# A change to a kernel

A Trainium2 kernel in Tile for eight cores. Each change is traced through the code before it is run; then its result is given, and at the end why.

## The inputs

From the reference program:

~~~python
kernel_name = 'mk_vit_tower_cls_d1_tok_img256_3e24b0'
~~~

The reference program's inputs, by name, type and shape, before any split over the cores:

~~~text
x: bfloat16 [32, 256, 64, 64]
cls_tok: bfloat16 [1, 1, 256]
L0_tok_ln_q_w: bfloat16 [256]
L0_tok_ln_q_b: bfloat16 [256]
L0_tok_Wq: bfloat16 [256, 256]
L0_tok_ln_kv_w: bfloat16 [256]
L0_tok_ln_kv_b: bfloat16 [256]
L0_tok_Wkv: bfloat16 [512, 256]
L0_tok_proj_w: bfloat16 [256, 256]
L0_tok_proj_b: bfloat16 [256]
L0_attn_W_ih: bfloat16 [256, 256]
L0_attn_W_hh: bfloat16 [256, 256]
L0_attn_b_ih: bfloat16 [256]
L0_attn_b_hh: bfloat16 [256]
L0_ffn_router_w: bfloat16 [8, 256]
L0_ffn_w1: bfloat16 [8, 256, 256]
L0_ffn_b1: bfloat16 [8, 256]
L0_ffn_w2: bfloat16 [8, 256, 256]
L0_ffn_b2: bfloat16 [8, 256]
~~~

## The kernel

This version passes the check below. Parts that the changes do not touch are left out, as marked.

~~~python
import ml_dtypes
import heapq
import re
import numpy as np
import concourse.bass as bass
import concourse.tile as tile
from concourse import mybir
AF = mybir.ActivationFunctionType
OP = mybir.AluOpType
AX = mybir.AxisListType
F32 = mybir.dt.float32
BF = mybir.dt.bfloat16
NG = 8
BIG = 1.0e30
def input_shard_spec():
    return {"x": (None, None, ("core_a", "core_b", "hbm"), None)}
def _consts():
    tok = np.arange(128)
    k, sy, px2, sx = tok // 32, (tok // 8) % 4, (tok // 4) % 2, tok % 4
    row = np.arange(128)
    p2 = (row // 8) % 2
    ident = np.eye(128)
# ... lines 23 to 34 left out
    def parse(t):
        out = []
        for g in re.findall(r"\([^)]*\)|\S+", t):
            out.append(g[1:-1].split() if g[0] == "(" else [g])
        return out
# ... lines 40 to 56 left out
    def __init__(self, make, shape, dt, space, tag, bufs):
        self.make, self.shape, self.dt, self.space, self.tag, self.bufs = make, list(shape), dt, space, tag, bufs
        self.real = None
        self.hist = []
        self.ops = []
        self.last_pe = None
        self.left = 0
        self.end = 0.0
    def __getitem__(self, k):
        n = int(np.prod(self.shape[1:]))
        return View(self, (), 0, self.shape[0], np.arange(n, dtype=np.int32).reshape([1] + self.shape[1:]))[k]
class View:
    def __init__(self, t, chain, p0, p1, ix):
        self.t, self.chain, self.p0, self.p1, self.ix = t, chain, p0, p1, ix
    def _sub(self, step, ix, p0=None, p1=None):
        return View(self.t, self.chain + (step,), self.p0 if p0 is None else p0, self.p1 if p1 is None else p1, ix)
    def __getitem__(self, k):
        kt = k if isinstance(k, tuple) else (k,)
        p0, p1, _ = kt[0].indices(self.p1 - self.p0)
        return self._sub(("ix", k), self.ix[(slice(None),) + kt[1:]], self.p0 + p0, self.p0 + p1)
    def rearrange(self, pat, **kw):
        return self._sub(("re", pat, kw), _rearr(self.ix, pat, kw))
    def unsqueeze(self, d):
        return self._sub(("un", d), np.expand_dims(self.ix, d))
    def broadcast_to(self, shape):
        return self._sub(("br", shape), np.broadcast_to(self.ix, [1] + list(shape[1:])))
    def resolve(self):
        r = self.t.real
        for st in self.chain:
            if st[0] == "ix":
                r = r[st[1]]
            elif st[0] == "re":
                r = r.rearrange(st[1], **st[2])
            elif st[0] == "un":
                r = r.unsqueeze(st[1])
            else:
                r = r.broadcast_to(st[1])
        return r
    @property
    def n(self):
        return int(np.prod(self.ix.shape[1:]))
    def box(self):
        return (self.p0, self.p1, int(self.ix.min()), int(self.ix.max()))
class Op:
    __slots__ = ("alts", "fn", "reads", "writes", "preds", "succ", "prio", "cnt", "ready", "eng", "start", "end", "seq", "allocs", "tiles", "bias", "defer", "weak", "wsucc", "key")
XLAT = 0.2
SELF = {"DVE": 0.13, "Pool": 0.1, "ACT": 0.15, "PE": 0.0}
WT = {"DVE": 1.6, "ACT": 1.3, "Pool": 1.0}
PERIOD = 14.0
ADJ = {}
CAPS = {"a": 2, "b": 3, "c": 3, "d": 3, "e": 2, "y": 1}
def _cost(eng, meth, out, ins, kw):
    n = max([out.n] + [v.n for v in ins]) if out is not None else 0
    if eng == "PE":
        return max(0.027, out.n / 1950.0 + 0.002) if out.n > 1 else 0.008
    psum = any(v.t.space == "ps" for v in ins + [out])
    half = all(v.t.dt == BF for v in ins + [out])
# ... lines 114 to 136 left out
class PeClock:
    TICK, OFF, ENTRY = 3.41333, 8.6, 3060.0
    def __init__(self):
        self.cols, self.st = {}, {}
    def state(self, k):
        if k not in self.st:
            s = 0
            if k > 0 and self.cols.get(k - 1, 0.0) >= self.ENTRY:
                s = min(2, self.state(k - 1) + 1)
            self.st[k] = s
        return self.st[k]
    def tick(self, t):
        return int((t + self.OFF) / self.TICK)
    def dur(self, t, n):
        return max(0.027, n * (0.8333, 0.4167, 0.5128)[self.state(self.tick(t))] / 1e3)
    def add(self, t, w):
        k = self.tick(t)
        self.cols[k] = self.cols.get(k, 0.0) + w
class Rec:
    fill = None
    def __init__(self):
        self.ops = []
        self.grp = 0.0
        self.age = 0.0
    def add(self, alts, fn, reads, writes, pe=False, bias=0.0):
        o = Op()
        o.alts, o.fn, o.reads, o.writes = alts, fn, reads, writes
        o.weak = set()
        o.preds, o.succ, o.allocs, o.seq, o.bias = set(), [], [], len(self.ops), bias - self.grp
        for vs, w in ((reads, False), (writes, True)):
            for v in vs:
                b = v.box() if v.t.space != "ps" else (0, 128, 0, 1 << 20)
# ... lines 169 to 196 left out
    def schedule(self):
        for o in self.ops:
            for p in sorted(o.preds, key=lambda q: q.seq):
                p.succ.append(o)
            o.wsucc = []
        for o in self.ops:
            for p in sorted(o.weak, key=lambda q: q.seq):
                p.wsucc.append(o)
        return self.attempt(PERIOD)
    def fillers(self, clk, t, until, banks, order):
        until -= 0.06
        while t < until:
            if clk.cols.get(clk.tick(t), 0.0) > clk.ENTRY + 300.0:
                t = (clk.tick(t) + 1) * clk.TICK - clk.OFF + 0.001
                continue
            can = [(0.0 if b is None else b.end, k) for k, b in enumerate(banks) if b is None or b.left == 0]
            can = [c for c in can if c[0] + XLAT <= t or getattr(banks[c[1]], 'junk', False)]
            if not can:
                t += 0.1
                continue
            k = max(can)[1]
            room = until - t
            n = next((m for m in (256, 128) if clk.dur(t, m) <= room), None)
# ... lines 220 to 224 left out
            if new:
                v = self.fill()
                v.bank, v.left, v.junk = k, 0, True
            v.end = t + d
            banks[k] = v
            o = Op()
            o.allocs, o.preds, o.reads, o.writes, o.seq, o.ready = [v] if new else [], set(), [], [v[:]], -1, t
            o.eng, o.start, o.end = "PE", t, t + d
            fn = self.junk(v, n)
            clk.add(t + d, n)
            order.append((o, ("PE", d, 0.0, fn)))
            t += d
    def attempt(self, period):
# ... lines 238 to 240 left out
        for o in reversed(ops):
            c = min(a[1] + abs(a[2]) for a in o.alts)
            o.prio = c + max((s.prio + (SELF.get(s.alts[0][0], 0.0) if s.alts[0][0] == o.alts[0][0] else XLAT) for s in o.succ), default=0.0)
        tiles = {}
        for o in ops:
# ... lines 246 to 249 left out
        for t in tiles.values():
            t.left, t.end = len(t.ops), 0.0
        ring, blocked, free = {}, {}, {}
        pend, avail = {}, {}
        order = []
        dma = 1.0
        nall = {}
        clk = PeClock()
# ... lines 258 to 267 left out
        def push(o):
            for a in o.alts:
                heapq.heappush(pend.setdefault(a[0], []), (o.ready, o.seq, o))
        def slot_ready(o):
            r = o.ready
            for t in o.allocs:
                if t.tag is None:
                    continue
                if t.space == "ps":
# ... lines 277 to 282 left out
                    if (used >= CAPS[tg] or (used == CAPS[tg] - 1 and t.age > first)
                            or nfree == 0 or (nfree == 1 and t.age > oldest)):
                        blocked.setdefault("ps", []).append(o)
                        return None
                    r = max(r, min(0.0 if b is None else b.end + XLAT for b in banks if b is None or b.left == 0))
                    continue
                q = ring[t.tag]
# ... lines 290 to 293 left out
                if k >= t.bufs:
                    old = q[k - t.bufs]
                    if old.left:
                        blocked.setdefault(t.tag, []).append(o)
                        return None
                    r = max(r, old.end + XLAT)
            return r
        def done(o):
            return o.eng is not None
# ... lines 303 to 307 left out
        while left:
            best = None
            for e in ("PE", "ACT", "DVE", "Pool", "SP"):
                f = free.get(e, 0.0)
                av, pe = avail.setdefault(e, []), pend.setdefault(e, [])
# ... lines 313 to 318 left out
                elif pe:
                    c = max(f, pe[0][0])
                else:
                    continue
                if best is None or c < best[0]:
                    best = (c, e)
            if best is None:
                raise RuntimeError("schedule stuck: " + str([(t.tag[2], t.age) for t in banks if t is not None and t.left]) + str({k: min((x.age for x in v), default=None) for k, v in waiting.items()}) + str(live) + str(sorted({(o.allocs[0].tag[2], o.allocs[0].age) for o in blocked.get("ps", ())})) + str([(k[2], nall[k], ring[k][nall[k]].age, ring[k][nall[k]].ops[0].cnt, [x.left for x in ring[k][max(0, nall[k] - 3):nall[k]]]) for k in blocked if k != "ps"]) + str({k: len(v) for k, v in blocked.items()}))
            c, e = best
            while pend[e] and pend[e][0][0] <= c:
# ... lines 329 to 332 left out
            while avail[e]:
# ... lines 334 to 337 left out
                if r is None:
                    continue
                if r > max(c, o.ready) + 1e-9:
                    o.ready = r
                    if r > c:
# ... lines 343 to 345 left out
                break
            if picked is None:
                continue
            o = picked
            alt = next(a for a in o.alts if a[0] == e)
            if len(o.alts) > 1 and o.defer < 4:
                fin, be = min((max(free.get(a[0], 0.0), c) + WT[a[0]] * a[1], a[0]) for a in o.alts)
                if be != e:
                    o.defer += 1
                    heapq.heappush(pend[e], (max(free.get(be, 0.0), c) + 0.1, o.seq, o))
                    continue
            o.eng, o.start = e, max(c, o.ready)
            dur = alt[1]
            if e == "PE":
                if self.fill is not None:
                    self.fillers(clk, free.get("PE", 0.6), o.start, banks, order)
                dur = clk.dur(o.start, alt[4])
                clk.add(o.start + dur, alt[5])
            free[e] = o.start + dur
            o.end = o.start + dur + alt[2]
            if alt[2] < 0:
                dma = max(dma, o.start + alt[1] + 1.3) - alt[2]
                o.end = dma + 1.0
            order.append((o, alt))
            left -= 1
            wake = False
            for t in o.allocs:
                if t.space == "ps":
                    waiting[t.tag[2]].remove(t)
                    live[t.tag[2]] += 1
                    t.bank = min((0.0 if b is None else b.end, k) for k, b in enumerate(banks) if b is None or b.left == 0)[1]
                    banks[t.bank] = t
                    wake = True
                elif t.tag is not None:
                    nall[t.tag] += 1
                    for b in blocked.pop(t.tag, ()):
                        if not done(b):
                            push(b)
            for t in o.tiles:
                t.left -= 1
                t.end = max(t.end, o.end)
                if t.left == 0 and t.space == "ps":
                    live[t.tag[2]] -= 1
                    wake = True
                if t.left == 0 and t.tag in blocked:
                    for b in blocked.pop(t.tag):
# ... lines 392 to 397 left out
            for s in o.wsucc:
                s.ready = max(s.ready, o.start)
                s.cnt -= 1
                if s.cnt == 0:
                    push(s)
            for s in o.succ:
                s.ready = max(s.ready, o.start + dur + SELF[e] if s.alts[0][0] == e and len(s.alts) == 1 and e != "SP" else o.end + XLAT)
                s.cnt -= 1
                if s.cnt == 0:
                    push(s)
        return order
class Eng:
    def __init__(self, rec, name, real):
        self.rec, self.name, self.real = rec, name, real
    def __getattr__(self, meth):
        def call(*args, **kw):
            args = [a[:] if isinstance(a, VTile) else a for a in args]
            out = kw.get("out", args[0] if args else None)
            outs = [v for v in (out, kw.get("accum_out")) if isinstance(v, View)]
            rd = [v for v in list(args) + list(kw.values()) if isinstance(v, View) and v is not out and v is not kw.get("accum_out")]
            real = self.real
            def fn():
                f = getattr(real, meth)
                a2 = [a.resolve() if isinstance(a, View) else a for a in args]
                k2 = {k: (v.resolve() if isinstance(v, View) else v) for k, v in kw.items()}
                return f(*a2, **k2)
            if meth == "dma_start":
                v = out if isinstance(out, View) else rd[0]
                nb = v.n * (v.p1 - v.p0) * (2 if v.t.dt == BF else 4)
                alts = [(self.name, 0.6 if self.name == "SP" else 0.1, -(nb / 300e3 + 0.1), fn)]
            else:
                kc = dict(kw)
                kc["_pos"] = args[1:] and [a for a in args if isinstance(a, OP)]
                alts = [(self.name, _cost(self.name, meth, out, rd, kc), 0.0, fn)]
                if self.name == "PE":
                    alts = [alts[0] + (out.n, out.n * (rd[0].p1 - rd[0].p0) / 128.0)]
            return self.rec.add(alts, fn, rd, outs, pe=self.name == "PE")
        return call
class Any:
    def __init__(self, *engs):
        self.engs = engs
    def _put(self, out, in_, how):
        alts = []
        for e in self.engs:
            meth, args, kw = how(e)
            def fn(e=e, meth=meth, args=args, kw=kw):
                a2 = [a.resolve() if isinstance(a, View) else a for a in args]
                return getattr(e.real, meth)(*a2, **kw)
            alts.append((e.name, _cost(e.name, meth, out, [in_], kw), 0.0, fn))
        return self.engs[0].rec.add(alts, alts[0][3], [in_], [out])
    def copy(self, out, in_):
        return self._put(out, in_, lambda e: ("copy" if e.name == "ACT" else "tensor_copy", (out, in_), {}))
    def mult(self, out, a, b):
        alts = []
        for e in self.engs:
            def fn(e=e):
                return e.real.tensor_tensor(out.resolve(), a.resolve(), b.resolve(), OP.mult)
            alts.append((e.name, _cost(e.name, "tensor_tensor", out, [a, b], {}), 0.0, fn))
        return self.engs[0].rec.add(alts, alts[0][3], [a, b], [out])
    def square(self, out, in_):
        return self._put(out, in_, lambda e: ("activation", (out, in_, AF.Square), {}) if e.name == "ACT" else ("tensor_tensor", (out, in_, in_, OP.mult), {}))
class Pool:
    def __init__(self, rec, pool, space, bufs):
        self.pool, self.space, self.bufs = pool, space, bufs
    def tile(self, shape, dt, name=None, tag=None, bufs=None):
        b = bufs or self.bufs
        tg = tag or name
        def make():
            if self.space == "ps":
                return self.pool.tile(shape, dt, name=f"bank{v.bank}", tag=f"bank{v.bank}", bufs=1)
            kw = {"name": name}
            if tag:
                kw["tag"] = tag
            if self.space != "dr":
                kw["bufs"] = b
            return self.pool.tile(shape, dt, **kw)
        v = VTile(make, shape, dt, self.space, (self.space, id(self.pool), tg), b)
        v.name = tg
        return v
def kernel(tc, ins, outs):
    nc = tc.nc
    out = outs[0]
    rec = Rec()
    V, S, G, PE = Eng(rec, "DVE", nc.vector), Eng(rec, "ACT", nc.scalar), Eng(rec, "Pool", nc.gpsimd), Eng(rec, "PE", nc.tensor)
    SP = Eng(rec, "SP", nc.sync)
    AD = Any(S, V)
    ADP = Any(G, S, V)
    DP = Any(V, G)
    x = ins["x"]
    carr = _consts()
    NCST = carr.shape[1]
    cdram = nc.inline_tensor(carr)
    from contextlib import ExitStack
    with ExitStack() as es:
        const = Pool(rec, es.enter_context(tc.sbuf_pool(name="const", bufs=1)), "sb", 1)
        wrk = Pool(rec, es.enter_context(tc.sbuf_pool(name="wrk", bufs=2)), "sb", 2)
        sml = Pool(rec, es.enter_context(tc.sbuf_pool(name="sml", bufs=3)), "sb", 3)
        ps = Pool(rec, es.enter_context(tc.psum_pool(name="ps", bufs=1)), "ps", 1)
        dr = Pool(rec, es.enter_context(tc.tile_pool(name="dr", bufs=2, space=bass.MemoryType.DRAM)), "dr", 2)
        NB = {k: 1 for k in CAPS}
        def mm_ps(shape, dt=F32, tag="c"):
            return ps.tile(shape, dt, name="p_" + tag, tag=tag, bufs=NB[tag])
        cst = const.tile([128, NCST], BF, name="cst")
        warm = const.tile([128, 256], BF, name="warm")
        def junk(v, n):
            return lambda: nc.tensor.matmul(v.real[:, 0:n], warm.real[:, 0:128], warm.real[:, 0:n], start=True, stop=True)
        rec.fill = lambda: ps.tile([128, 256], F32, name="p_w", tag="w")
        rec.junk = junk
        rec.grp = -4.0
        V.memset(warm[:], 0.0)
        rec.grp = -3.0
        SP.dma_start(cst[:], cdram[:, :])
        ident = cst[:, 0:128]
        poolm = cst[:, 128:136]
        sel = [cst[:, 136:200], cst[:, 200:264]]
        sel_any = cst[:, 264:328]
        hmask = cst[:, 328:332]
        ones2 = cst[:, 332:460]
        pm = cst[:, 460:462]
        mc = cst[:, 462:470]
        xg = [None] * NG
        def load_x(g):
            rec.grp = rec.age = float(g)
            xg[g] = wrk.tile([128, 2, 4, 512], BF, name="x", bufs=2)
            for ch in range(2):
                src = x[4 * g:4 * g + 4, ch * 128:(ch + 1) * 128, :, :].rearrange("i c r w -> c i (r w)")
                op = SP.dma_start(xg[g][:, ch, :, :], src)
            return op
        nat = wrk.tile([128, 16, 256], BF, name="nat", tag="every2", bufs=1)
        free = [0]
        def bload(name, eng):
            if name == "L0_tok_proj_b":
                t = const.tile([128, 256], BF, name="b_" + name)[:]
            else:
                t = nat[:, free[0], :]
                free[0] += 1
            eng.dma_start(t, ins[name][:].unsqueeze(0).broadcast_to([128, 256]))
            return t
        def wload(name, a, eng):
            t = nat[:, free[0]:free[0] + a, :]
            free[0] += a
            eng.dma_start(t, ins[name][:, :].rearrange("(a p) c -> p a c", p=128))
            return t
        load_x(0)
        rec.grp = -1.0
        wq_n = wload("L0_tok_Wq", 2, S)
        lqw = bload("L0_tok_ln_q_w", S)
# ... lines 545 to 549 left out
        load_x(1)
        rec.grp = 0.3
        clsb = const.tile([32, 256], BF, name="clsb")
        SP.dma_start(clsb[:], ins["cls_tok"][:, :, :].rearrange("a b c -> (a b) c").broadcast_to([32, 256]))
        wih_n = wload("L0_attn_W_ih", 2, SP)
        whh_n = wload("L0_attn_W_hh", 2, SP)
        brow = const.tile([128, 256], BF, name="brow")
        G.memset(brow[:], 0.0)
        SP.dma_start(brow[0:1, :], ins["L0_attn_b_ih"][:].unsqueeze(0))
        SP.dma_start(brow[1:2, :], ins["L0_attn_b_hh"][:].unsqueeze(0))
        pj_n = wload("L0_tok_proj_w", 2, SP)
        rw_n = const.tile([8, 256], BF, name="rw_n")
        SP.dma_start(rw_n[:], ins["L0_ffn_router_w"][:, :])
        b1_n = const.tile([8, 256], BF, name="b1_n")
        SP.dma_start(b1_n[:], ins["L0_ffn_b1"][:, :])
        load_x(2)
        rec.grp = 3.0
        b2p = const.tile([128, 256], BF, name="b2p")
        G.memset(b2p[:], 0.0)
        SP.dma_start(b2p[0:8, :], ins["L0_ffn_b2"][:, :])
        w1 = const.tile([128, 8, 2, 256], BF, name="w1")
        w2 = const.tile([128, 8, 2, 256], BF, name="w2")
        late = [SP.dma_start(w1[:].rearrange("p e a f -> p (e a) f"), ins["L0_ffn_w1"][:, :, :].rearrange("e (a p) f -> p (e a) f", p=128)),
                SP.dma_start(w2[:].rearrange("p e a f -> p (e a) f"), ins["L0_ffn_w2"][:, :, :].rearrange("e (a p) f -> p (e a) f", p=128))
]
        for g in range(3, NG):
            op = load_x(g)
            if g == 3:
                for o in late:
                    rec.ops.remove(o)
                    rec.ops.append(o)
                    o.weak.add(op)
        neghalf = const.tile([128, 16], F32, name="neghalf")
        V.memset(neghalf[:], -0.5)
        onescol = const.tile([128, 1], BF, name="onescol")
        V.memset(onescol[:], 1.0 / 256)
        rec.grp = rec.age = -1.0
        def fold(dst, src, w_b, scale):
            t = wrk.tile([128, 256], F32, name="fold_t", tag="res2", bufs=2)
            s = sml.tile([128, 1], F32, name="fold_s")
            V.scalar_tensor_tensor(t[:], src, 1.0, w_b, OP.mult, OP.mult, accum_out=s[:])
            V.tensor_scalar(s[:], s[:], -1.0 / 256, None, OP.mult)
            V.tensor_scalar(dst, t[:], s[:], scale, OP.add, OP.mult)
        def bias_col(dst, src, b_b, scale):
            t = wrk.tile([128, 256], F32, name="fold_t", tag="res2", bufs=2)
            V.scalar_tensor_tensor(t[:], src, scale, b_b, OP.mult, OP.mult, accum_out=dst)
        def wtrans(name, src, tag):
            dst = const.tile([128, 2, 256], BF, name=name)
            p = mm_ps([128, 2, 256], BF, tag=tag)
            for a in range(2):
                for ch in range(2):
                    PE.transpose(p[:, ch, a * 128:(a + 1) * 128], src[:, a, ch * 128:(ch + 1) * 128], ident)
            AD.copy(dst[:], p[:])
            return dst
        wq_f = wrk.tile([128, 2, 256], BF, name="wq_f", tag="hs", bufs=5)
        wk_f = wrk.tile([128, 2, 256], BF, name="wk_f", tag="hs", bufs=5)
        wv_f = wrk.tile([128, 2, 256], BF, name="wv_f", tag="hs", bufs=5)
        wk_e = const.tile([128, 2, 4, 256], BF, name="wk_e")
        qb = const.tile([128, 2], F32, name="qb")
        vb = const.tile([128, 2], F32, name="vb")
        W = {}
        pjf = const.tile([128, 256], F32, name="pjf")
        def prep_tok():
            hmf = const.tile([128, 4], F32, name="hmf")
            G.tensor_copy(hmf[:], hmask)
            for a in range(2):
                fold(wq_f[:, a, :], wq_n[:, a, :], lqw, 1.0 / 16)
            W["wq"] = wtrans("wqT", wq_f, "c")
            yield
            for a in range(2):
                fold(wk_f[:, a, :], wkv_n[:, a, :], lkw, 1.0)
                bias_col(qb[:, a:a + 1], wq_n[:, a, :], lqb, 1.0 / 16)
            yield
            for a in range(2):
                for j in range(4):
                    V.tensor_scalar(wk_e[:, a, j, :], wk_f[:, a, :], hmf[:, j:j + 1], None, OP.mult)
            yield
            for a in range(2):
                fold(wv_f[:, a, :], wkv_n[:, 2 + a, :], lkw, 1.0)
                bias_col(vb[:, a:a + 1], wkv_n[:, 2 + a, :], lkb, 1.0)
            W["wv"] = wtrans("wvT", wv_f, "c")
            yield
            W["pj"] = wtrans("pjT", pj_n, "c")
            vbx = const.tile([128, 2, 128], BF, name="vbx")
            V.tensor_copy(vbx[:], vb[:].unsqueeze(2).broadcast_to([128, 2, 128]))
            pv = mm_ps([128, 256])
            for a in range(2):
                PE.matmul(pv[:], vbx[:, a, :], W["pj"][:, a, :], start=a == 0, stop=a == 1)
            V.tensor_tensor(pjf[:], pv[:], pjb, OP.add)
            yield
        atx = []
        for i in range(2):
            t = const.tile([128, 16, 64], BF, name=f"atx{i}")
            V.memset(t[:], 0.0)
            atx.append(t)
        scd = []
        for i in range(2):
            t = const.tile([128, 528], BF, name=f"scd{i}")
# ... lines 648 to 650 left out
        for i in range(3):
            t = const.tile([128, 128], BF, name=f"cwp{i}")
            G.memset(t[:], 0.0)
            cwp.append(t)
        def ln_stats(src, n, u):
            st = sml.tile([128, 6], F32, name="bnst" + u)
            V.bn_stats(st[:n, :], src)
            mv = sml.tile([128, 2], F32, name="bnmv" + u)
            V.bn_aggr(mv[:n, :], st[:n, :])
            ve = sml.tile([128, 1], F32, name="bnve" + u)
            V.tensor_scalar(ve[:n, :], mv[:n, 1:2], 1e-5, None, OP.add)
            rs = sml.tile([128, 1], F32, name="bnrs" + u)
            G.tensor_tensor(rs[:n, :], ve[:n, :], neghalf[:n, 0:1], OP.pow)
            return mv, rs
        def ln_apply(dst, src, n, u):
            mv, rs = ln_stats(src, n, u)
            V.tensor_scalar(dst, src, mv[:n, 0:1], rs[:n, :], OP.subtract, OP.mult)
        def transpose_rows(dst, src, n, tag="d"):
            p = mm_ps([128, 2, 128], BF, tag=tag)
            for ch in range(2):
                PE.transpose(p[:, ch, 0:n], src[:n, ch * 128:(ch + 1) * 128], ident[0:n, 0:n])
            S.copy(dst, p[:, :, 0:n])
        def rnn(xnT, hT, h_prev, nsteps, w, tag="d"):
            n = nsteps * w
            rp = mm_ps([128, 2, 128], tag=tag)
            for oh in range(2):
                for ch in range(2):
                    PE.matmul(rp[:, oh, 0:n], W["ih"][:, ch, oh * 128:(oh + 1) * 128], xnT[:, ch, 0:n], start=oh == 0 and ch == 0, stop=False, skip_group_check=True)
                PE.matmul(rp[:, oh, 0:n], brow[:, oh * 128:(oh + 1) * 128], ones2[:, 0:n], start=False, stop=False, skip_group_check=True)
            yield
            for t in range(nsteps):
                sl = slice(t * w, (t + 1) * w)
                if h_prev is not None:
                    for oh in range(2):
                        for kh in range(2):
                            PE.matmul(rp[:, oh, sl], W["hh"][:, kh, oh * 128:(oh + 1) * 128], h_prev[:, kh, :], start=False, stop=True, skip_group_check=True)
                S.activation(hT[:, :, sl], rp[:, :, sl], AF.Tanh)
                h_prev = hT[:, :, sl]
                yield
        def exp_neg(dst, src, shape, n, u=""):
            th = wrk.tile(shape, F32, name=f"th{len(shape)}")
            S.activation(th[:n], src, AF.Tanh, scale=0.5)
            V.tensor_scalar(th[:n], th[:n], -0.5, 0.5, OP.mult, OP.add)
            V.reciprocal(dst, th[:n])
        def post_rnn(h0, hT, n, ynT_dst, cT_dst, acc0, cp, tag="d", last=False):
            u, nb = ("", None) if n == 128 else ("k", 1)
            hp = mm_ps([128, 256], BF, tag=tag)
            for kh in range(2):
                PE.transpose(hp[:n, kh * 128:(kh + 1) * 128], hT[:, kh, 0:n], ident)
            h1 = wrk.tile([128, 256], F32, name="h1" + u, bufs=nb)
            V.tensor_tensor(h1[:n, :], hp[:n, :], h0, OP.add)
            yn = wrk.tile([128, 256], BF, name="yn" + u, bufs=nb)
# ... lines 703 to 711 left out
            m8 = sml.tile([128, 8], F32, name="m8" + u, bufs=nb)
            V.max(m8[:n, :], lg[:n, :])
            d = sml.tile([128, 8], F32, name="lgd" + u, bufs=nb)
            V.tensor_scalar(d[:n, :], lg[:n, :], m8[:n, 0:1], None, OP.subtract)
            yield
            e = sml.tile([128, 8], F32, name="lge" + u, bufs=nb)
            z = sml.tile([128, 1], F32, name="lgz" + u, bufs=nb)
# ... lines 719 to 721 left out
            em = sml.tile([128, 8], F32, name="lgem" + u, bufs=nb)
            s2 = sml.tile([128, 1], F32, name="lgs2" + u, bufs=nb)
            V.scalar_tensor_tensor(em[:n, :], lg[:n, :], m8[:n, 1:2], e[:n, :], OP.is_ge, OP.mult, accum_out=s2[:n, :])
            V.scalar_tensor_tensor(s2[:n, :], z[:n, :], 1e-12, s2[:n, :], OP.mult, OP.max)
            V.reciprocal(s2[:n, :], s2[:n, :])
            V.tensor_scalar(cp[:n, 0:8], em[:n, :], s2[:n, :], None, OP.mult)
            if last:
                V.tensor_scalar(cwf[:n, :], em[:n, :], s2[:n, :], None, OP.mult)
            ctp = mm_ps([128, 128], BF, tag=tag)
            PE.transpose(ctp[:, 0:n], cp[:n, :], ident[:n, :n])
            S.copy(cT_dst, ctp[:, 0:n])
            yield
        CH = [[0, 1], [2, 3], [4, 5], [NG, 6], [7]]
        ynTs, cTs, where = [], [], {}
        for c, gs in enumerate(CH):
            ynTs.append(const.tile([128, 2, 256], BF, name=f"ynT{c}"))
            cTs.append(const.tile([128, 256], BF, name=f"cT{c}"))
# ... lines 739 to 743 left out
        accs = [const.tile([128, 256], F32, name=f"acc{g}") for g in range(NG + 1)]
        cwf = const.tile([128, 8], F32, name="cwf")
        rwT = const.tile([128, 2, 8], BF, name="rwT")
        b1T = const.tile([128, 2, 8], F32, name="b1T")
        def run_cls():
# ... lines 749 to 759 left out
            xn = wrk.tile([128, 256], BF, name="xnc", bufs=1)
            ln_apply(xn[:32, :], clsb[:], 32, "k")
            xnT = wrk.tile([128, 2, 128], BF, name="xncT", bufs=1)
            transpose_rows(xnT[:, :, 0:32], xn, 32, "y")
            yield
            hT = const.tile([128, 2, 32], BF, name="cls_hT")
# ... lines 766 to 769 left out
        def xtile(buf, t, ch):
            return buf[:, ch * 16 + t, :]
        def stage_a(g, ctx):
            X = xg[g]
            xr = wrk.tile([128, 32, 128], BF, name="xr", bufs=4)
            xin = X[:].rearrange("c a i (p r) -> c (a i p) r", p=2).rearrange("c n (s q e) -> c n q s e", s=4, e=8)
            xou = xr[:].rearrange("c (n b) (k s e) -> c n (b k) s e", b=2, k=4, s=4)
            for n in range(2):
                DP.copy(xou[:, 8 * n:8 * n + 8], xin[:, 8 * n:8 * n + 8])
                yield
            x2 = []
            for pc in range(8):
                ch, tq = pc % 2, pc // 2
                t2 = wrk.tile([128, 4, 128], BF, name="x2", bufs=8)
# ... lines 784 to 787 left out
            xt = wrk.tile([128, 16, 256], BF, name="xt", bufs=4)
            for q4 in range(4):
                xp = mm_ps([128, 4, 256], BF, tag="a")
                for tt in range(4):
                    t = q4 * 4 + tt
                    for ch in range(2):
                        PE.transpose(xp[:, tt, ch * 128:(ch + 1) * 128], xtile(xr, t, ch), ident)
                AD.copy(xt[:, q4 * 4:(q4 + 1) * 4, :], xp[:])
                yield
            rfp = mm_ps([128, 256], tag="a")
# ... lines 798 to 800 left out
            for t in range(16):
                for ch in range(2):
                    PE.matmul(rfv[:, ch, t * 8:(t + 1) * 8], xt[:, t, ch * 128:(ch + 1) * 128], poolm, start=(t == 0 and ch == 0), stop=True, skip_group_check=True)
            for t in range(16):
                for ch in range(2):
                    PE.matmul(stv[:, t, 0:1], xtile(xr, t, ch), onescol[:], start=t == 0 and ch == 0, stop=ch == 1, skip_group_check=True)
                for ch in range(2):
                    PE.matmul(stv[:, t, 1:2], x2[(t // 4) * 2 + ch][:, t % 4, :], onescol[:], start=False, stop=ch == 1, skip_group_check=True)
            rf = wrk.tile([128, 2, 128], BF, name="rf")
            AD.copy(rf[:], rfv)
            sts = sml.tile([128, 16, 2], F32, name="sts")
            V.tensor_copy(sts[:], stv)
            yield
            msq = sml.tile([128, 16], F32, name="msq")
            V.tensor_tensor(msq[:], sts[:, :, 0], sts[:, :, 0], OP.mult)
            V.scalar_tensor_tensor(msq[:], sts[:, :, 1], 1e-5, msq[:], OP.add, OP.subtract)
            rstd = sml.tile([128, 16], F32, name="rstd")
            G.tensor_tensor(rstd[:], msq[:], neghalf[:], OP.pow)
            rex = wrk.tile([128, 16, 2, 8], BF, name="rex")
            G.tensor_tensor(rex[:], rstd[:].unsqueeze(2).unsqueeze(3).broadcast_to([128, 16, 2, 8]), pm.unsqueeze(1).unsqueeze(3).broadcast_to([128, 16, 2, 8]), OP.mult)
            ctx.update(xr=xr, xt=xt, rf=rf, rex=rex)
            yield
        def stage_b(g, ctx):
# ... lines 824 to 827 left out
            rfb = wrk.tile([128, 256], F32, name="rfb", bufs=3)
            _, rq = ln_stats(rtp[:], 128, "q")
            V.tensor_tensor(rfb[:], rtp[:], pjf[:], OP.add)
            yield
            qp = mm_ps([128, 256], tag="b")
            for ch in range(2):
                PE.matmul(qp[:], rf[:, ch, :], W["wq"][:, ch, :], start=ch == 0, stop=ch == 1)
            qs = wrk.tile([128, 256], BF, name="qs")
            S.activation(qs[:], qp[:], AF.Copy, scale=rq[:])
            yield
            qtp = mm_ps([128, 2, 128], BF, tag="b")
            for a in range(2):
                PE.transpose(qtp[:, a, :], qs[:, a * 128:(a + 1) * 128], ident)
            qT = wrk.tile([128, 2, 128], BF, name="qT")
            for a in range(2):
                V.tensor_scalar(qT[:, a, :], qtp[:, a, :], qb[:, a:a + 1], None, OP.add)
            yield
            T = wrk.tile([128, 2, 128, 8], BF, name="T", bufs=1)
            for a in range(2):
                for ch in range(2):
                    tp = mm_ps([128, 4, 128], tag="b")
                    for j in range(4):
                        PE.matmul(tp[:, j, :], wk_e[:, a, j, ch * 128:(ch + 1) * 128], qT[:, a, :], start=j == 0, stop=True, skip_group_check=True)
                    AD.copy(T[:, ch, :, a * 4:(a + 1) * 4].rearrange("c p h -> c h p"), tp[:])
                    yield
            sc = scd[g % 2]
            scw = sc[:].rearrange("p (s q) -> p s q", q=264)[:, :, 0:256].rearrange("p s (t f) -> p t s f", f=16)[:, :, :, 0:8]
            for hf in range(2):
                sp = mm_ps([128, 8, 64], tag="b")
                for t8 in range(8):
                    t = hf * 8 + t8
                    for ch in range(2):
                        PE.matmul(sp[:, t8, :], xtile(xr, t, ch), T[:, ch, t * 8:(t + 1) * 8, :].rearrange("c p h -> c (p h)"), start=(t8 == 0 and ch == 0), stop=ch == 1, skip_group_check=True)
                for k in range(4):
                    r = slice(32 * k, 32 * k + 32)
                    S.copy(scw[r, hf * 8:hf * 8 + 8], sp[r, :, 16 * k:16 * k + 16].rearrange("p t (s h) -> p t s h", h=8))
                yield
            ctx.update(sc=sc, rfb=rfb)
        def stage_c(g, ctx):
            xt, sc, rex, rfb = ctx["xt"], ctx["sc"], ctx["rex"], ctx["rfb"]
            sq = mm_ps([128, 4, 64])
            for pk in range(2):
                PE.matmul(sq[:, 2 + pk, :], rex[:, pk * 8:(pk + 1) * 8, :, :].rearrange("p t a h -> p (t a h)"), sel_any, start=pk == 0, stop=True, skip_group_check=True)
            for pk in range(2):
                for p in range(2):
                    PE.matmul(sq[:, pk, :], sc[:, p * 256 + pk * 128:p * 256 + pk * 128 + 128], sel[p], start=False, stop=p == 1, skip_group_check=True)
            rts = wrk.tile([128, 128], BF, name="rts")
            S.copy(rts[:], sq[:, 2:4, :].rearrange("p k f -> p (k f)"))
            dd = wrk.tile([128, 8, 16], F32, name="dd")
            V.tensor_tensor(dd[:].rearrange("p k f -> p (k f)"), sq[:, 0:2, :].rearrange("p k f -> p (k f)"), rts[:], OP.mult)
            yield
            mx = sml.tile([128, 8], F32, name="mx")
            V.tensor_reduce(mx[:], dd[:], AX.X, OP.max)
            V.tensor_tensor(dd[:], dd[:], mx[:].unsqueeze(2).broadcast_to([128, 8, 16]), OP.subtract)
            yield
            uu = wrk.tile([128, 8, 16], F32, name="uu")
            exp_neg(uu[:], dd[:], [128, 8, 16], 128)
            yield
            sm = sml.tile([128, 8], F32, name="sm")
# ... lines 887 to 890 left out
            ac = wrk.tile([128, 8, 16], BF, name="ac")
            V.scalar_tensor_tensor(ac[:], uu[:], -1.0, sm[:].unsqueeze(2).broadcast_to([128, 8, 16]), OP.add, OP.mult)
            acv = ac[:].rearrange("p k f -> p (k f)")
            V.tensor_tensor(acv, acv, rts[:], OP.mult)
            aa = wrk.tile([128, 8, 32], BF, name="aa")
            DP.mult(aa[:].rearrange("p k (s x e) -> p (k s) x e", x=2, e=4), acv.rearrange("p (n e) -> p n e", e=4).unsqueeze(2).broadcast_to([128, 32, 2, 4]),
                            mc.rearrange("p (x e) -> p x e", e=4).unsqueeze(1).broadcast_to([128, 32, 2, 4]))
            yield
# ... lines 899 to 901 left out
            AT = atx[g % 2]
# ... lines 903 to 906 left out
            z = wrk.tile([128, 2, 8, 128], BF, name="z", bufs=1)
            for ch in range(2):
                for hf in range(2):
                    zp = mm_ps([128, 8, 64])
                    for t8 in range(8):
                        t = hf * 8 + t8
                        PE.matmul(zp[:, t8, :], xt[:, t, ch * 128:(ch + 1) * 128], AT[:, t, :], start=t8 == 0, stop=True, skip_group_check=True)
                    AD.copy(z[:, ch, :, hf * 64:(hf + 1) * 64].rearrange("c h p -> c p h"), zp[:].rearrange("c t (p h) -> c (t p) h", h=8))
                    yield
            op = mm_ps([128, 256])
            for ch in range(2):
                for h in range(8):
                    PE.matmul(op[:, h * 32:(h + 1) * 32], z[:, ch, h, :], W["wv"][:, ch, h * 32:(h + 1) * 32], start=(ch == 0 and h == 0), stop=ch == 1, skip_group_check=True)
            os_ = wrk.tile([128, 256], BF, name="os")
            S.copy(os_[:], op[:])
            yield
            otp = mm_ps([128, 2, 128], BF)
            for a in range(2):
                PE.transpose(otp[:, a, :], os_[:, a * 128:(a + 1) * 128], ident)
            oT = wrk.tile([128, 2, 128], BF, name="oT")
            AD.copy(oT[:], otp[:])
            yield
            pp = mm_ps([128, 256])
            for a in range(2):
                PE.matmul(pp[:], oT[:, a, :], W["pj"][:, a, :], start=a == 0, stop=a == 1)
            h0 = wrk.tile([128, 256], F32, name="h0")
# ... lines 933 to 935 left out
        def stage_d(g, ctx):
            h0 = ctx["h0"]
            xn = wrk.tile([128, 256], BF, name="xn")
            ln_apply(xn[:], h0[:], 128, "x")
            yield
            xnT = wrk.tile([128, 2, 128], BF, name="xnT")
            transpose_rows(xnT[:], xn, 128)
            yield
            hT = wrk.tile([128, 2, 128], BF, name="hT")
# ... lines 945 to 948 left out
        def publish(real, res):
            k = len(real)
            every = wrk.tile([128, 8, k, 256], BF, name=f"every{k}", tag=f"every{k}" + ("z" if NG - 1 in real else ""), bufs=1)[:]
            ev, rv = every.rearrange("p r g f -> p r (g f)"), res[:].rearrange("p g f -> p (g f)")
            def send(ev=ev, rv=rv):
                e_, r_ = ev.resolve(), rv.resolve()
                with tc.collective(replica_groups=[list(range(8))], shared_outs=[e_], sems=1) as cc:
                    (recv,) = cc.sems
                    inc = cc.remote_dma_broadcast_einops(e_, r_, remote_sem=recv, repeat="R p f -> S p R f")
                    cc.wait_inc(recv, inc, acquire=[e_])
            rec.add([("Pool", 1.0, 2.6, send)], send, [rv], [ev])
            for i, g in enumerate(real):
                for t in range(4):
                    (S if t % 2 and g == NG - 1 else SP).dma_start(out[4 * g + t, 1:257, :].rearrange("(r q) c -> q r c", q=32), every[32 * t:32 * t + 32, :, i, :])
        def moe_tail(g, yT, cT):
            cw, acc = cwf, accs[g]
            yp = mm_ps([128, 256], tag="d")
            PE.matmul(yp[:], cT[:, 0:128], b2p[:], start=True, stop=True)
            V.tensor_tensor(acc[:], yp[:], acc[:], OP.add)
            res = wrk.tile([128, 1, 256], BF, name="res1")
            hq = []
            def down(e):
                dp = mm_ps([128, 256], tag="c")
                for fh in range(2):
                    PE.matmul(dp[:], hq[e][:, fh, 0:128], w2[:, e, fh, :], start=fh == 0, stop=fh == 1)
                V.scalar_tensor_tensor(res[:, 0, :] if e == 7 else acc[:], dp[:], cw[:, e:e + 1], acc[:], OP.mult, OP.add)
            for e in range(8):
                hp = mm_ps([128, 2, 128], tag="a")
                for fh in range(2):
                    for ch in range(2):
                        PE.matmul(hp[:, fh, :], w1[:, e, ch, fh * 128:(fh + 1) * 128], yT[:, ch, 0:128], start=fh == 0 and ch == 0, stop=ch == 1, skip_group_check=True)
                hs = wrk.tile([128, 2, 256], BF, name="hs", bufs=5)
                for fh in range(2):
                    S.activation(hs[:, fh, 0:128], hp[:, fh, :], AF.Gelu, bias=b1T[:, fh, e:e + 1])
                hq.append(hs)
                yield
                if e:
                    down(e - 1)
            down(7)
            publish([g], res)
            yield
        def moe(c):
            gs = CH[c]
            n = sum(where[g][2] for g in gs)
            yT, cT = ynTs[c], cTs[c]
            if c == len(CH) - 1:
                yield from moe_tail(gs[0], yT, cT)
                return
            cd = dr.tile([8, n], BF, name=f"cd{c}")
            SP.dma_start(cd[:, :], cT[0:8, 0:n])
            cB = [wrk.tile([128, 4, 256], BF, name=f"cB{k}", bufs=1) for k in range(2)]
            for k in range(2):
                SP.dma_start(cB[k][:, :, 0:n], cd[4 * k:4 * k + 4, :].unsqueeze(0).broadcast_to([128, 4, n]))
            yp = mm_ps([128, 2, 256], tag="y")
            for i, g in enumerate(gs):
                o = where[g][1]
                PE.matmul(yp[:, i, :], cT[:, o:o + 128], b2p[:], start=i == 0, stop=False, skip_group_check=True)
            def up(e):
                hp = mm_ps([128, 2, 256], tag="e")
                for fh in range(2):
                    for ch in range(2):
                        PE.matmul(hp[:, fh, 0:n], w1[:, e, ch, fh * 128:(fh + 1) * 128], yT[:, ch, 0:n], start=fh == 0 and ch == 0, stop=ch == 1, skip_group_check=True)
                hs = wrk.tile([128, 2, 256], BF, name="hs", bufs=5)
                for fh in range(2):
                    S.activation(hs[:, fh, 0:n], hp[:, fh, 0:n], AF.Gelu, bias=b1T[:, fh, e:e + 1])
                DP.mult(hs[:, :, 0:n], hs[:, :, 0:n], cB[e // 4][:, e % 4, 0:n].unsqueeze(1).broadcast_to([128, 2, n]))
                return hs
            def down(e, hs):
                for i, g in enumerate(gs):
                    o = where[g][1]
                    for fh in range(2):
                        PE.matmul(yp[:, i, :], hs[:, fh, o:o + 128], w2[:, e, fh, :], start=False, stop=(e == 7 and fh == 1), skip_group_check=True)
            hq = []
            for e in range(8):
                hq.append(up(e))
                yield
                if e >= 1:
                    down(e - 1, hq[e - 1])
                yield
            down(7, hq[7])
            real = [g for g in gs if g != NG]
            res = wrk.tile([128, len(real), 256], BF, name=f"res{len(real)}")
            for i, g in enumerate(gs):
                if g == NG:
                    rc = wrk.tile([32, 256], BF, name="rc")
                    V.tensor_tensor(rc[:], yp[0:32, i, :], accs[g][0:32, :], OP.add)
                    SP.dma_start(out[:, 0, :], rc[:])
                else:
                    V.tensor_tensor(res[:, real.index(g), :], yp[:, i, :], accs[g][:], OP.add)
# ... lines 1038 to 1043 left out
        def adv(its):
            for it in list(its):
                rec.grp, rec.age = it[0], it[2]
                try:
                    next(it[1])
                except StopIteration:
                    its.remove(it)
# ... lines 1051 to 1062 left out
        while slow:
            adv(slow)
        order = rec.schedule()
        with tc.manual_schedule(engines={mybir.EngineType.PE, mybir.EngineType.Activation, mybir.EngineType.DVE, mybir.EngineType.Pool, mybir.EngineType.SP}):
            for o, alt in order:
                for t in o.allocs:
                    t.real = t.make()
                alt[3]()
~~~

## The check

Each version is built for the chip and then run in the instruction-level simulator with its race detector on. The run must end, and the outputs must be finite and agree with the reference within bounds. A version can fail by a data race, a semaphore race, a deadlock, NaN or inf, wrong values, a read of memory that it has not written, or a refusal by the build. The simulator fills memory that was never written with NaN and refuses most reads of bytes that still belong to an earlier tile. Tile gives a tile its slot at its first write; tiles of one tag take their slots in the order in which the code first writes them, while other ready work may be reordered; a deadlock over slots is found when the kernel is built. The race detector takes semaphore waits and drains, with what follows from them, as order. Queue order serves between TensorE's matmuls and transposes, except in the row-tile case below; on another engine it does not order a compute instruction's write after an earlier compute instruction's read, whatever the distance. It also counts as data races, when nothing orders them, two engines on one PSUM bank and 32-partition quadrant, reads included; two matmuls from different row tiles of one tiling mode into one bank and quadrant; and two Pool instructions in which different Q7 cores both read or both write the same 16 partitions, the cores being counted from each operand's start partition. A wait on an engine's compute instruction covers its earlier compute instructions. Most reads of SBUF or PSUM bytes last written under another tensor's name are refused, padding included.

## Change 1, to the kernel above

~~~diff
--- before.py
+++ after.py
@@ -601,17 +601,14 @@
                     PE.transpose(p[:, ch, a * 128:(a + 1) * 128], src[:, a, ch * 128:(ch + 1) * 128], ident)
             AD.copy(dst[:], p[:])
             return dst
-        wq_f = wrk.tile([128, 2, 256], BF, name="wq_f", tag="hs", bufs=5)
-        wk_f = wrk.tile([128, 2, 256], BF, name="wk_f", tag="hs", bufs=5)
-        wv_f = wrk.tile([128, 2, 256], BF, name="wv_f", tag="hs", bufs=5)
-        wk_e = const.tile([128, 2, 4, 256], BF, name="wk_e")
+        wq_f = wrk.tile([128, 2, 256], BF, name="wq_f", tag="hs", bufs=7)
+        wk_f = const.tile([128, 2, 256], BF, name="wk_f")
+        wv_f = wrk.tile([128, 2, 256], BF, name="wv_f", tag="hs", bufs=7)
         qb = const.tile([128, 2], F32, name="qb")
         vb = const.tile([128, 2], F32, name="vb")
         W = {}
         pjf = const.tile([128, 256], F32, name="pjf")
         def prep_tok():
-            hmf = const.tile([128, 4], F32, name="hmf")
-            G.tensor_copy(hmf[:], hmask)
             for a in range(2):
                 fold(wq_f[:, a, :], wq_n[:, a, :], lqw, 1.0 / 16)
             W["wq"] = wtrans("wqT", wq_f, "c")
@@ -619,10 +616,6 @@
             for a in range(2):
                 fold(wk_f[:, a, :], wkv_n[:, a, :], lkw, 1.0)
                 bias_col(qb[:, a:a + 1], wq_n[:, a, :], lqb, 1.0 / 16)
-            yield
-            for a in range(2):
-                for j in range(4):
-                    V.tensor_scalar(wk_e[:, a, j, :], wk_f[:, a, :], hmf[:, j:j + 1], None, OP.mult)
             yield
             for a in range(2):
                 fold(wv_f[:, a, :], wkv_n[:, 2 + a, :], lkw, 1.0)
@@ -847,7 +840,7 @@
                 for ch in range(2):
                     tp = mm_ps([128, 4, 128], tag="b")
                     for j in range(4):
-                        PE.matmul(tp[:, j, :], wk_e[:, a, j, ch * 128:(ch + 1) * 128], qT[:, a, :], start=j == 0, stop=True, skip_group_check=True)
+                        PE.matmul(tp[:, j, :], wk_f[32 * j:32 * j + 32, a, ch * 128:(ch + 1) * 128], qT[32 * j:32 * j + 32, a, :], start=j == 0, stop=True, skip_group_check=True)
                     AD.copy(T[:, ch, :, a * 4:(a + 1) * 4].rearrange("c p h -> c h p"), tp[:])
                     yield
             sc = scd[g % 2]
@@ -977,7 +970,7 @@
                 for fh in range(2):
                     for ch in range(2):
                         PE.matmul(hp[:, fh, :], w1[:, e, ch, fh * 128:(fh + 1) * 128], yT[:, ch, 0:128], start=fh == 0 and ch == 0, stop=ch == 1, skip_group_check=True)
-                hs = wrk.tile([128, 2, 256], BF, name="hs", bufs=5)
+                hs = wrk.tile([128, 2, 256], BF, name="hs", bufs=7)
                 for fh in range(2):
                     S.activation(hs[:, fh, 0:128], hp[:, fh, :], AF.Gelu, bias=b1T[:, fh, e:e + 1])
                 hq.append(hs)
@@ -1008,7 +1001,7 @@
                 for fh in range(2):
                     for ch in range(2):
                         PE.matmul(hp[:, fh, 0:n], w1[:, e, ch, fh * 128:(fh + 1) * 128], yT[:, ch, 0:n], start=fh == 0 and ch == 0, stop=ch == 1, skip_group_check=True)
-                hs = wrk.tile([128, 2, 256], BF, name="hs", bufs=5)
+                hs = wrk.tile([128, 2, 256], BF, name="hs", bufs=7)
                 for fh in range(2):
                     S.activation(hs[:, fh, 0:n], hp[:, fh, 0:n], AF.Gelu, bias=b1T[:, fh, e:e + 1])
                 DP.mult(hs[:, :, 0:n], hs[:, :, 0:n], cB[e // 4][:, e % 4, 0:n].unsqueeze(1).broadcast_to([128, 2, n]))
~~~

### Trace

1. The diff, hunk by hunk.
- Hunk 1: `wq_f` and `wv_f` keep the tag "hs" with `bufs` 5 to 7. `wk_f` moves from that tag into `const`. `wk_e` (`const`, [128,2,4,256] BF) is dropped, and so are `hmf` and its `G.tensor_copy(hmf[:], hmask)`.
- Hunk 2: the eight `V.tensor_scalar(wk_e[...])` and one `yield` in `prep_tok` go.
- Hunk 3: the matmul into `tp` takes `wk_f[32 * j:32 * j + 32, a, ...]` and `qT[32 * j:32 * j + 32, a, :]` in place of the 128-partition masked `wk_e` and whole `qT`. It touches the PSUM tag "b".
- Hunks 4 and 5: `hs` in `moe_tail` and `moe` goes from `bufs=5` to 7.

2. Space. One "hs" slot is 2*256*2 = 1024 bytes per partition, so two more cost 2048. `wk_f` in `const` costs 1024. `wk_e` gives back 2*4*256*2 = 4096, and `hmf` gives back a little more. The net is a decrease of at least 1024 bytes, so SBUF does not run out because of this.

3. The ring of "hs". Can the larger ring or the departed `wk_f` stall the schedule? All three kinds of allocation now say 7, and `Pool.tile` takes `b = bufs or self.bufs`, so the tag is consistent. The order of first writes is `wq_f`, `wv_f`, then the `hs` tiles. The ring test is `if k >= t.bufs: old = q[k - t.bufs]`. With 7, allocation 7 waits on allocation 0 (`wq_f`), whose last reader is the transposes in `wtrans("wqT", ...)`. Those transposes do not depend on any `hs`. A wider ring only relaxes the waits.

4. The life of `wk_f`. It used to be read only by the removed `tensor_scalar` ops and is now read by every group's `stage_b`. In `const` with its own name it has a single slot and no successor, so it stays in place. Its writers are `fold(wk_f[:, a, :], wkv_n[:, a, :], lkw, 1.0)` for a = 0 and 1, which fill 2*256 columns on all 128 partitions. The new read of `wk_f[32j:32j+32, a, ch*128:...]` lies inside those bytes and under the same name. The framework's dependency comes from `v.box()`, where `p0` and `p1` are cut by `kt[0].indices(self.p1 - self.p0)`, giving 0-32, 32-64, 64-96 and 96-128. These overlap the 0-128 write, so the write-before-read edge is visible in the Tile instructions as well.

5. The value computed. Before, `wk_e[:, a, j, :]` was `wk_f` times `hmf[:, j]`. The lines of `_consts` that build `hmask` are left out. From the shape (four columns at 328:332) and the replacement, a mask of one 32-partition head block per column is consistent with a contraction over only those 32 partitions. The shape of the result does not change: lhsT is [32,128], rhs is [32,128], output is [128,128], with K = 32. The mask's contents are not printed, so the equality is plausible but not established. The removed multiplications also took BF16 to BF16 by a factor of presumably 1 or 0, which adds no rounding.

6. Legality of the operands. `wk_f` and `qT` are both SBUF BF and both start at partition 32*j, that is 0, 32, 64 and 96. The Trainium skill's TensorE page gives 0/32/64/96 as the allowed start partitions for a tile position, and says the row position follows where lhsT and rhs start. Both operands match each other, and the output starts at partition 0 with M = 128, so the tile is 32 rows by 128 columns at (32j, 0). No refusal follows from this.

7. The scheduling model in `Eng` uses `out.n * (rd[0].p1 - rd[0].p0) / 128.0`, which becomes 128*32/128 = 32 per matmul. This only alters `PeClock`, hence the order and the fillers, not any result.

8. The PSUM target. `tp = mm_ps([128, 4, 128], tag="b")` is fp32, 4*128*4 = 2048 bytes, exactly one bank, on all four quadrants. First trip (g = 0, a = 0, ch = 0):
- j = 0: rows 0-31, row tile 0, writes columns 0-127 of the bank, `start=True`.
- j = 1: rows 32-63, row tile 1, writes columns 128-255 of the same bank.
- j = 2: rows 64-95, row tile 2, columns 256-383.
- j = 3: rows 96-127, row tile 3, columns 384-511.

All four write partitions 0-127, hence every quadrant of that one bank. The middle trip (a = 0, ch = 1) and the last (a = 1, ch = 1) have the same pattern in another `tp`.

9. Does anything order j = 0 against j = 1? The four matmuls are adjacent PE instructions. They write disjoint columns, so there is no data dependency beyond same-engine order, and no other engine's work sits between them to carry a wait. In `order` they are emitted on PE one after another, or perhaps with filler matmuls or other PE ops between them, but without any wait on their own completion. Tile gives two TensorE instructions in one bank queue order only, and queue order is stated to be enough except across row tiles. The Trainium skill's PSUM page says that different row tiles may not access one PSUM bank at the same time, that the hardware does not restrict it, and that two TensorE writes from different row tiles of one tiling mode into one bank and quadrant raise the collision error. The TensorE page adds that small-K matmuls at different row groups run concurrently, about 4 ns apart. With 128 columns each, tile 1 starts long before tile 0 has finished.

10. Might the concurrency be avoided by a different tiling mode? In the old code all four had K = 128, with one row tile covering the array, so queue order served. Now all four have K = 32 and M = 128, one mode, at different rows. The `start` bit also matters little: j = 0 clears the bank's bits and j = 1..3 overwrite clear columns, which would be right if ordered. The collision remains.

11. The AD copy afterwards, `AD.copy(T[:, ch, :, a * 4:(a + 1) * 4]...`, reads the whole `tp` and is ordered behind the matmuls by Tile, so the first unordered pair is among the matmuls themselves.

12. Removed waits. The removed `G.tensor_copy` and DVE ops carried the waits from Pool to DVE on `hmf` and from DVE to PE on `wk_e`. The PE now waits on DVE's `fold` of `wk_f` instead, through the tracked read. `hmask` merely loses its reader. The dropped `yield` only shifts the interleaving of `prep_tok`.

13. Weighing. Space, ring, initialisation and alignment hold. The certain fault is in `stage_b`: four row tiles write one bank and the same quadrants with nothing but queue order between them, which the race detector counts as a data race. It is met at the first `tp` of group 0 on every schedule. The lines left out of `stage_b` (824 to 827) and `_consts` do not bear on it. The forecast is that the build completes and the run is stopped by a PSUM data race.

Verdict before the run: it fails with a data race (chance of passing: 4 in 100).

### Result

The version failed with a data race.

~~~text
concourse.bass_interp.WorkerRaceCondition: Worker process crashed during simulation: 1 (exit code 1), 2 (exit code 1), 3 (exit code 1), 4 (exit code 1), 5 (exit code 1), 6 (exit code 1), 7 (exit code 1), 8 (exit code 1)
Worker 1 raised bass_rust.PsumBankConflict: PSUM bank conflict (core 0): PE WRITE(bank5_609) and the earlier PE WRITE(bank5_609) both use PSUM bank 6, partitions 0-31, and nothing orders them: the earlier instruction is PE instruction #570 and engine PE is only synchronized with PE instructions through #492. PSUM collision: two Tensor Engine matmuls from different row tiles (stationary operands at SBUF partitions 0 and 32, tiling mode 32x128) write the same PSUM bank quadrant (partitions 0-127 and 0-127) without ordering. The PE array runs different row tiles of one tiling mode concurrently; o [cut]
Prior Instruction I-610 :  PE Matmult wait:S[DVE_88]>=56 out=[dt.float32@bank5_609_set:[[512, 128], [1, 128]]] in=[dt.bfloat16@qT_590_set:[[256, 32], [1, 128]], dt.bfloat16@wk_f_206_set:[[512, 32], [1, 128]]] start_tensor_calc=True stop_tensor_calc=True tile_size=(32, 128) tile_position=(0, 0) ldweights=False  layer=timed_kernel
Current Instruction I-618 :  PE Matmult out=[dt.float32@bank5_609_set+128:[[512, 128], [1, 128]]] in=[dt.bfloat16@qT_590_set+8192:[[256, 32], [1, 128]], dt.bfloat16@wk_f_206_set+16384:[[512, 32], [1, 128]]] start_tensor_calc=False stop_tensor_calc=True tile_size=(32, 128) tile_position=(32, 0) ldweights=False  layer=timed_kernel
Prior Instruction Traceback:
File "kernel.py", line 1063, in kernel
alt[3]()
File "kernel.py", line 423, in fn
return f(*a2, **k2)
~~~

## Trying a fix

Steps 8 and 9 found this fault: `bank5_609` takes I-610 at tile_position (0, 0) and I-618 at (32, 0), and PE is synchronized only through #492. Each PSUM tile needs one row tile. Making `j` the outer loop supplies that with four tiles per group, as before.

~~~diff
--- before.py
+++ after.py
@@ -837,11 +837,12 @@
             yield
             T = wrk.tile([128, 2, 128, 8], BF, name="T", bufs=1)
-            for a in range(2):
-                for ch in range(2):
-                    tp = mm_ps([128, 4, 128], tag="b")
-                    for j in range(4):
-                        PE.matmul(tp[:, j, :], wk_f[32 * j:32 * j + 32, a, ch * 128:(ch + 1) * 128], qT[32 * j:32 * j + 32, a, :], start=j == 0, stop=True, skip_group_check=True)
-                    AD.copy(T[:, ch, :, a * 4:(a + 1) * 4].rearrange("c p h -> c h p"), tp[:])
-                    yield
+            Tj = T[:].rearrange("c x p (a j) -> c j a x p", a=2)
+            for j in range(4):
+                tp = mm_ps([128, 2, 2, 128], tag="b")
+                for a in range(2):
+                    for ch in range(2):
+                        PE.matmul(tp[:, a, ch, :], wk_f[32 * j:32 * j + 32, a, ch * 128:(ch + 1) * 128], qT[32 * j:32 * j + 32, a, :], start=a == 0 and ch == 0, stop=True, skip_group_check=True)
+                AD.copy(Tj[:, j], tp[:])
+                yield
             sc = scd[g % 2]
             scw = sc[:].rearrange("p (s q) -> p s q", q=264)[:, :, 0:256].rearrange("p s (t f) -> p t s f", f=16)[:, :, :, 0:8]
~~~

All four writes to one `tp` now come from one row tile, and its bank is reused only after the copy has read it. The tile is still 2*2*128*4 = 2048 bytes, and the count stays four. The new risk is the copy's view: head a*4+j must land at the same place in `T`, through three free dimensions. The copies' boxes now overlap, which only adds order. Likely the mask was the 32-row head block, so the values should agree. Chance of passing: 86 in 100.

The patched version passed the check.

The run confirms that one row tile per `tp` ends the collision, and that the values agree within bounds; the patched version was not run on a chip. The patch cures the fault and keeps the whole change. It gives up some freedom: copies for `ch` 0 and 1 had disjoint boxes in `T`, and now all four overlap. The forecast's reading of the mask guessed at left-out `_consts` lines; the pass supports it.

## Why change 1 failed

The deciding rule, stated by the message and the Trainium skill's PSUM page, is that queue order does not order writes from different row tiles of one tiling mode in one bank and quadrant. Before the change, each masked `wk_e` operand had K = 128, so the matmuls used a single row tile and queue order served.

The hazard is real on the chip: the page records error 1004 for such writes at four or more fp32 columns per matmul, and these have 128.

The trace in hindsight. The forecast was right, and for the right cause; steps 8 and 9 decided it. Step 5 rested on the left-out lines of `_consts`, and the first run stopped at the collision. The patched version keeps the 32-row slices and agrees with the reference, which bears the block mask out. It also keeps step 3's larger ring and runs to the end with it.

To carry over. When a masked full-height matmul operand is replaced by 32-partition slices, check whether the resulting row tiles write the same PSUM bank and quadrant. Queue order on TensorE does not order them. Grouping the outputs so that each bank takes one row tile keeps the slices. The try's "needs one row tile" is stricter than the rule: a wait for the earlier row tile's matmul to complete would also order the writes.
